# A change to a kernel

A Trainium2 kernel in raw Bass. Each change is traced through the code before it is run; then its result is given, and at the end why.

## The inputs

The reference program's inputs, by name, type and shape:

~~~text
L0_attn_x: float32 [2, 1024, 256]
L0_attn_W_key: float32 [64, 256]
L0_attn_W_value: float32 [64, 256]
L0_attn_W_output: float32 [256, 64]
L0_attn_W_shift: float32 [256, 256]
L0_attn_gate: float32 [256]
L0_attn_time_decay: float32 [64]
L0_attn_time_first: float32 [64]
L0_attn_ln_gamma: float32 [256]
L0_attn_ln_beta: float32 [256]
L0_ffn_W0: float32 [1024, 256]
L0_ffn_bias0: float32 [1024]
L0_ffn_W1: float32 [256, 1024]
L0_ffn_bias1: float32 [256]
L1_attn_Wq: float32 [256, 256]
L1_attn_bq: float32 [256]
L1_attn_Wk: float32 [256, 256]
L1_attn_bk: float32 [256]
L1_attn_Wv: float32 [256, 256]
L1_attn_bv: float32 [256]
L1_attn_Wo: float32 [256, 256]
L1_attn_bo: float32 [256]
L1_ffn_gate_w: float32 [8, 256]
L1_ffn_expert_fc1: float32 [8, 176, 256]
L1_ffn_expert_fc2: float32 [8, 176, 256]
L1_ffn_expert_proj: float32 [8, 256, 176]
L1_ffn_shared_fc1: float32 [704, 256]
L1_ffn_shared_fc2: float32 [704, 256]
L1_ffn_shared_proj: float32 [256, 704]
L1_ffn_shared_gate_w: float32 [1, 256]
~~~

## The kernel

This version passes the check below. Parts that the changes do not touch are left out, as marked.

~~~python
from contextlib import ExitStack
import math
import numpy as np
import concourse.bass as bass
from concourse import mybir
F32, F16 = mybir.dt.float32, mybir.dt.float16
ALU, ACT, AX = mybir.AluOpType, mybir.ActivationFunctionType, mybir.AxisListType
P = 128
B, T, D = 2, 1024, 256
KD = D // P
GT = 4
GW = GT * P
NG = B * T // GW
# ... lines 14 to 21 left out
H = 16
DH = D // H
TT = T // P
HH = H // 2
QH = 4
NQ = B * H // QH
VW = DH + 1
KR = 4 + 3 * DH
KM = 96
QC = T // 512
MU = QH * TT
# ... lines 33 to 63 left out
def block_kernel(nc, x_in, w_in, small_in, rows_in, ident_in, sel_in, order_in, masks_in, alibi_in, out):
    ctx = ExitStack()
    with ctx:
        def sb(name, shape, dt):
            return ctx.enter_context(nc.sbuf_tensor(name, shape, dt))
        def sem(name):
            return ctx.enter_context(nc.semaphore(name))
# ... lines 71 to 86 left out
        x = sb("x", [P, NG * GT, D], F32)
        xTh = sb("xTh", [P, KD, NG * GW], F16)
        xTl = sb("xTl", [P, KD, NG * GW], F16)
# ... lines 90 to 99 left out
        stage_raw = sb("stage", [P, NG * GT * D], F32)
# ... lines 101 to 107 left out
        hT = sb("hT", [P, FC, GW], F16)
        t16 = sb("t16", [P, 2, 2 * D], F16)
        sg = moe_part("sg", [P, 2, GW], F32)
        pr = moe_part("pr", [P, 2, GW], F32)
        u32 = moe_part("u32", [P, 2, GW], F32)
        uh = moe_part("uh", [P, 2, GW], F16)
        ul = moe_part("ul", [P, 2, GW], F16)
# ... lines 115 to 125 left out
        cT = sb("cT", [2 * NR, GW], F16)
# ... lines 127 to 132 left out
        zTh = wkv_part("zTh", [P, 2, KD, GW], F16)
        zTl = wkv_part("zTl", [P, 2, KD, GW], F16)
# ... lines 135 to 138 left out
        ka = wkv_part("ka", [P, GW], F32)
        eg = ka[:, 0:D]
        ev = wkv_part("ev", [P, GW], F32)
        kb = wkv_part("kb", [P, GW], F32)
        wkv = wkv_part("wkv", [P, GW], F32)
        decayw = wkv_part("decayw", [P, GW], F32)
        st32 = wkv_part("st32", [P, GW], F32)
        sth = wkv_part("sth", [P, GW], F16)
        stl = wkv_part("stl", [P, GW], F16)
# ... lines 148 to 153 left out
        vals = att_part("vals", [P, B * 2 * TT * HH * VW], F32)
        vals_by = vals.rearrange("p (m t h c) -> p m t h c", m=B * 2, t=TT, h=HH)
        prob_t = att_part("prob_t", [P, 2, QH * 512], F32).rearrange("p a (j c) -> p a j c", j=QH)
        rest = prob_t.rearrange("p a j c -> p (a j c)")
        p32 = rest[:, 0:2 * GW].rearrange("p (a c) -> p a c", a=2)
        psplit = rest[:, 2 * GW:4 * GW].bitcast(F16).rearrange("p (a h c) -> p a h c", a=2, h=2)
        att = stage_raw[:].rearrange("p (t d) -> p t d", d=QH * DH)
        aTh, aTl = [wh[:, i * KD * GW:(i + 1) * KD * GW].rearrange("p (k c) -> p k c", k=KD) for i in range(2)]
        o32 = t16[:].rearrange("p a b -> p (a b)").bitcast(F32)
        mxs = sb("mxs", [P, MU], F32)
        mneg = sb("mneg", [P, QC, MU // QC], F16)
        vq = hT[:, 1:1 + 2 * TT * QH * VW * 2 // GW + 1, :].rearrange("p a b -> p (a b)").bitcast(F32)[
            :, 0:2 * TT * QH * VW].rearrange("p (a t r) -> p a t r", a=2, t=TT)
        mT = hT[0:MU // QC, 0, :].rearrange("p (a h c) -> p a h c", a=2, h=QC)
# ... lines 168 to 170 left out
        low_banks = [ctx.enter_context(nc.psum_tensor(f"bank{i}", [P, 512], F32)) for i in range(2)]
        mid = ctx.enter_context(nc.psum_tensor("mid", [P, 4, 512], F32))
        bank = [low_banks[0][:], low_banks[1][:]] + [mid[:, i, :] for i in range(4)]
        ybank = ctx.enter_context(nc.psum_tensor("ybank", [P, 2, 512], F32))
        tp = bank[0].bitcast(F16).rearrange("p (k c) -> p k c", k=KD)
        order4 = order[:].unsqueeze(1).to_broadcast([P, GT, NE])
        zth_bank, ztl_bank = [[bank[i].bitcast(F16).rearrange("p (k c) -> p k c", k=KD) for i in pair]
                              for pair in ((1, 2), (3, 1))]
        y_of = [ybank, mid[:, 0:2, :]]
        ath_bank, atl_bank = [bank[i].bitcast(F16).rearrange("p (k c) -> p k c", k=KD) for i in (2, 3)]
        ya = [mid[:, 2:4, :]] * 2 + [ybank] * 2
# ... lines 182 to 190 left out
        x_done = sem("x_done")
# ... lines 192 to 201 left out
        tl_ready = sem("tl_ready")
        xTh_done = sem("xTh_done")
        xTl_done = sem("xTl_done")
# ... lines 205 to 255 left out
        qk_ready = sem("qk_ready")
# ... lines 257 to 261 left out
        scratch_done = [sem(f"scratch_done{i}") for i in range(2)]
        pos_done = sem("pos_done")
        fill_done = sem("fill_done")
        vones_done = sem("vones_done")
        vq_done = sem("vq_done")
        op_in = [sem(f"op_in{i}") for i in range(2)]
        ql_in = [sem(f"ql_in{i}") for i in range(2)]
# ... lines 269 to 288 left out
        op_dram = nc.dram_tensor("scratch_operands", [2, B * 2, KR * HH, T], F16).ap()
        RT_STEPS = 16
        def tokens(g, t=0, n=GW):
            return bass.ds(g * GW + t * P, n)
        def tiles(g, t=0, n=GT):
            return bass.ds(g * GT + t, n)
        def W(parts, col, n, rows_=P):
            return parts[0:rows_, col:col + n]
# ... lines 297 to 304 left out
        def pe_transpose_low(pe, n, ns):
            pe.wait_ge(nl_done, ns + 1)
# ... lines 307 to 311 left out
        def pe_router(pe, ns, g):
            pe.wait_ge(xTl_done, ns + 1)
            for t in range(GT):
                for i, (xs, ws) in enumerate(((xTh, wh), (xTh, wl), (xTl, wh))):
                    for k in range(KD):
                        last = nc.tensor.matmul(bank[0][:, t * NR:(t + 1) * NR], xs[:, k, tokens(g, t, P)],
                                                W(ws, O_RT + k * NR, NR), start=(i == 0 and k == 0),
# ... lines 319 to 325 left out
        def pe_ffn(pe, n, f, g, steps):
            pe.wait_ge(xTh_done, n + 1)
            def hidden(c):
                for k in range(KD):
                    for i, ws in enumerate((wh, wl)):
                        last = nc.tensor.matmul(bank[2 + c % 4], W(ws, O_W0 + k * FF + c * P, P),
                                                xTh[:, k, tokens(g)], start=(k == 0 and i == 0),
                                                stop=(k == KD - 1 and i == 1))
                last.then_inc(h_ready, 1)
            def project(c):
                pe.wait_ge(gelu_done, FC * f + c + 1)
                if c == 0:
                    pe.wait_ge(x_done, n + 1)
                    pe.wait_ge(w_low, 5)
                for t in range(GT):
                    for i, ws in enumerate((wh, wl)):
                        last = nc.tensor.matmul(ybank[:, t // 2, (t % 2) * D:(t % 2 + 1) * D],
                                                hT[:, c, t * P:(t + 1) * P], W(ws, O_W1 + c * D, D),
# ... lines 344 to 347 left out
            for c in range(FC):
# ... lines 349 to 351 left out
                for step in steps.get(c, ()):
# ... lines 353 to 355 left out
        def pe_moe(pe, n, ns, m, g, steps):
            def hidden(c):
                rows_ = P if c < MC - 1 else ML
                for off, bk in ((O_F1, bank[2 + c % 2]), (O_F2, bank[4 + c % 2])):
                    for k in range(KD):
                        for i, (ws, xs) in enumerate(((wh, xTh), (wh, xTl), (wl, xTh))):
                            last = nc.tensor.matmul(bk[0:rows_, :], W(ws, off + k * FM + c * P, rows_),
                                                    xs[:, k, tokens(g)], start=(k == 0 and i == 0),
                                                    stop=(k == KD - 1 and i == 2))
                    if off == O_F1:
# ... lines 366 to 368 left out
                nc.tensor.matmul(bank[1][0:rows_, :], sel[:, c * P:c * P + rows_], cT[:],
                                 start=True, stop=True).then_inc(C_ready, 1)
            def project(c):
                rows_ = P if c < MC - 1 else ML
                pe.wait_ge(ul_done, MC * m + c + 1)
                if c == 0:
                    pe.wait_ge(x_done, n + 1)
                for t in range(GT):
                    for i, (us, ws) in enumerate(((uh, wh), (uh, wl), (ul, wh))):
                        last = nc.tensor.matmul(ybank[:, t // 2, (t % 2) * D:(t % 2 + 1) * D],
                                                us[0:rows_, c % 2, t * P:(t + 1) * P],
                                                W(ws, O_PR + c * D, D, rows_),
# ... lines 381 to 385 left out
            pe.wait_ge(xTl_done, ns + 1)
            pe.wait_ge(cT_done, m + 1)
            for c in range(MC):
# ... lines 389 to 391 left out
                for step in steps.get(c, ()):
                    step(pe)
            project(MC - 1)
        def pe_wkv(pe, b):
# ... lines 396 to 398 left out
            pe.wait_ge(xTl_done, q + 2)
            pe.wait_ge(x_done, n + 1)
            for j in range(2):
                for t in range(GT):
                    for i, (xs, ws) in enumerate(((xTh, wh), (xTh, wl), (xTl, wh))):
                        for k in range(KD):
                            last = nc.tensor.matmul(y_of[j][:, t // 2, (t % 2) * D:(t % 2 + 1) * D],
                                                    xs[:, k, bass.ds((2 * b + 1 - j) * GW + t * P, P)],
                                                    W(ws, O_SH + k * D, D),
                                                    start=(i == 0 and k == 0), stop=(i == 2 and k == KD - 1))
                last.then_inc(sh_ready, 1)
            for parts, banks, done, ready in ((zh, zth_bank, zh_done, zth_ready), (zl, ztl_bank, zl_done, ztl_ready)):
                for j in range(2):
# ... lines 412 to 414 left out
                    for t in range(GT):
                        for k in range(KD):
                            last = nc.tensor.transpose(banks[j][:, k, t * P:(t + 1) * P],
                                                       parts[:, j, t, k * P:(k + 1) * P], ident[:])
                    last.then_inc(ready, 1)
            for j in range(2):
                pe.wait_ge(zTh_done, q + j + 1)
                pe.wait_ge(zTl_done, q + j + 1)
                for off, bk in ((O_WK, bank[4]), (O_WV, bank[5])):
                    for k in range(KD):
                        for i, (ws, zs) in enumerate(((wh, zTh), (wh, zTl), (wl, zTh))):
                            last = nc.tensor.matmul(bk[j * NST:(j + 1) * NST, :], W(ws, off + k * NST, NST),
# ... lines 427 to 429 left out
            pe.wait_ge(xTl_done, q + 2)
# ... lines 431 to 434 left out
            nc.tensor.matmul(bank[1][NST:2 * NST, 0:1], ident32[0:NST, 0:NST], st32[0:NST, GW - 1:GW],
                             start=True, stop=True).then_inc(carry_ready, 1)
            for j in range(2):
# ... lines 438 to 440 left out
                for t in range(GT):
                    for i, (ss, ws) in enumerate(((sth, wh), (sth, wl), (stl, wh))):
                        last = nc.tensor.matmul(y_of[j][:, t // 2, (t % 2) * D:(t % 2 + 1) * D],
                                                ss[rows_, t * P:(t + 1) * P], ws[rows_, O_WO:O_WO + D],
                                                start=(i == 0), stop=(i == 2))
                last.then_inc(y_ready, 1)
                if j == 0:
                    pe.wait_ge(xTl_done, q + 3)
# ... lines 449 to 455 left out
        def act_high_out(act, n, g):
            act.wait_ge(th_ready, n + 1)
            nc.scalar.copy(xTh[:, :, tokens(g)], tp).then_inc(xTh_done, 1)
# ... lines 459 to 464 left out
        def act_weights(act, r, j):
            act.wait_ge(w_in_done[j], 16 * (r + 1))
            nc.scalar.activation(wh[:, bass.ds((RING * r + j) * WCH, WCH)], stage[:, j, :], ACT.Copy,
                                 scale=WS).then_inc(w_high, 1)
        def act_ffn(act, f, steps):
            for c in range(FC):
                act.wait_ge(h_ready, FC * f + c + 1)
                nc.scalar.activation(hT[:, c, :], bank[2 + c % 4], ACT.Gelu, bias=small[:, S_B0 + c:S_B0 + c + 1],
                                     scale=1 / WS).then_inc(gelu_done, 1)
                for step in steps.get(c, ()):
                    step(act)
        def act_moe(act, m, steps):
            for c in range(MC):
                rows_ = P if c < MC - 1 else ML
                act.wait_ge(h1_ready, MC * m + c + 1)
                nc.scalar.activation(sg[0:rows_, c % 2, :], bank[2 + c % 2][0:rows_, :], ACT.Silu,
# ... lines 481 to 483 left out
                for step in steps.get(c, ()):
                    step(act)
        def act_wkv(act, b):
# ... lines 487 to 495 left out
            nc.scalar.activation(ka[:], bank[4], ACT.Exp, scale=-1 / WS).then_inc(ek_done, 1)
            act_high_out(act, n + 2, (q + 2) % NG)
# ... lines 498 to 505 left out
            act_high_out(act, n + 3, (q + 3) % NG)
# ... lines 507 to 509 left out
        def dve_moments(dve, n, g, first=False):
            dve.wait_ge(x_done, 1 if first else n - 2)
# ... lines 512 to 531 left out
        def dve_low(dve, n, ns):
            dve.wait_ge(nh_done, n + 1)
            if not isinstance(ns, int) or ns:
                dve.wait_ge(tl_ready, ns)
            nc.vector.tensor_tensor(nl[:], n32[:], nh[:], ALU.subtract).then_inc(nl_done, 1)
        def dve_low_out(dve, ns, g):
            dve.wait_ge(tl_ready, ns + 1)
            nc.vector.tensor_copy(xTl[:, :, tokens(g)], tp).then_inc(xTl_done, 1)
# ... lines 540 to 543 left out
        def dve_routes(dve, m):
# ... lines 545 to 552 left out
            step(nc.vector.tensor_scalar(lg[:], bank[0][:, 0:GT * NR].rearrange("p (t r) -> p t r", r=NR), 1 / WS,
# ... lines 554 to 587 left out
        def dve_weights(dve, r, j):
            dve.wait_ge(w_high, RING * r + j + 1)
            c = bass.ds((RING * r + j) * WCH, WCH)
            nc.vector.scalar_tensor_tensor(wl[:, c], stage[:, j, :], WS, wh[:, c], ALU.mult,
                                           ALU.subtract).then_inc(w_low, 1)
        def dve_ffn_sum(dve, n, f, g):
            dve.wait_ge(y_ready, n + 1)
            for h in range(2):
                nc.vector.scalar_tensor_tensor(t16[:, h, :].rearrange("p (t d) -> p t d", t=2),
                                               ybank[:, h, :].rearrange("p (t d) -> p t d", t=2), 1 / WS,
                                               row(R_B1, 2), ALU.mult, ALU.add).then_inc(t16_done, 1)
            for h in range(2):
                dve.wait_ge(t16_done, 2 * f + h + 1)
                xs = x[:, tiles(g, 2 * h, 2), :]
                last = nc.vector.scalar_tensor_tensor(xs, t16[:, h, :].rearrange("p (t d) -> p t d", t=2), 0.5, xs,
                                                      ALU.mult, ALU.add)
            last.then_inc(x_done, 1)
        def dve_sum(dve, n, g, factor, y=ybank):
            dve.wait_ge(y_ready, n + 1)
            for h in range(2):
                xs = x[:, tiles(g, 2 * h, 2), :]
                last = nc.vector.scalar_tensor_tensor(xs, y[:, h, :].rearrange("p (t d) -> p t d", t=2), factor, xs,
                                                      ALU.mult, ALU.add)
            last.then_inc(x_done, 1)
        def dve_moe(dve, m, steps):
            for c in range(MC):
# ... lines 614 to 616 left out
                nc.vector.tensor_tensor(pr[0:rows_, c % 2, :], bank[4 + c % 2][0:rows_, :], sg[0:rows_, c % 2, :],
                                        ALU.mult).then_inc(pr_done, 1)
                dve.wait_ge(pr_done, MC * m + c + 1)
                nc.vector.tensor_tensor(u32[0:rows_, c % 2, :], bank[1][0:rows_, :], pr[0:rows_, c % 2, :],
                                        ALU.mult).then_inc(u32_done, 1)
                for step in steps.get(c, ()):
                    step(dve)
        def dve_wkv(dve, b):
            n, q = 4 + 2 * b, 2 * b
            na, nb, ga, gb = n + 2, n + 3, (q + 2) % NG, (q + 3) % NG
# ... lines 627 to 674 left out
            nc.vector.scalar_tensor_tensor(wkv[:], bank[5], 1 / WS, ev[:], ALU.mult, ALU.mult).then_inc(wkv_done, 1)
# ... lines 676 to 680 left out
            nc.vector.tensor_tensor_scan(st32[NST:2 * NST, :], decayw[NST:2 * NST, :], wkv[NST:2 * NST, :],
                                         bank[1][NST:2 * NST, 0:1], ALU.mult, ALU.add).then_inc(st_done, 1)
# ... lines 683 to 686 left out
                if j == 0:
                    dve_skip(dve, nb, 1)
            dve_low(dve, nb, q + 3)
            for j in range(2):
                dve_sum(dve, n + j, 2 * b + j, 1 / WS, y_of[j])
            dve_low_out(dve, q + 3, gb)
        def pool_root(pool, n, src, dst, src_done, dst_done):
            pool.wait_ge(src_done, n + 1)
            nc.gpsimd.tensor_tensor(dst[:], src[:], mhalf[:], ALU.pow).then_inc(dst_done, 1)
        def pool_moe(pool, m, steps):
            for c in range(MC):
                rows_ = P if c < MC - 1 else ML
                pool.wait_ge(uh_done, MC * m + c + 1)
                nc.gpsimd.tensor_tensor(ul[0:rows_, c % 2, :], u32[0:rows_, c % 2, :], uh[0:rows_, c % 2, :],
                                        ALU.subtract).then_inc(ul_done, 1)
                for step in steps.get(c, ()):
                    step(pool)
        STEPS = [(qc, kt) for qc in reversed(range(QC)) for kt in range(4 * (qc + 1))]
        NS = len(STEPS)
        HEAVY = MU // QC
        M_SLOTS = {}
        for v in range(MU):
            slot = 2 + 28 * v // HEAVY if v < HEAVY else 31 + 17 * (v - HEAVY) // HEAVY
            M_SLOTS.setdefault(slot, []).append(v)
        M_OUT = sum(len(vs) for slot, vs in M_SLOTS.items() if slot < QH * (4 * QC + 2))
        HALF = 4 * QC
# ... lines 713 to 719 stand in the diff
                for m in range(KD):
                    o = 2 * i + m
                    if o >= 2:
# ... lines 723 to 763 stand in the diff
            last.then_inc(v_done, 1)
        PLACES = (((0, 2), (1,)), ((0, 1), (2,)))
        def sp_qkv(sp, a, b, j):
            for o in range(4):
                for part, done in ((0, ph_done), (1, pl_done)):
# ... lines 769 to 775 stand in the diff
            op = (qop, kop)[c]
            src = op_dram[c, bass.ds(i, 1), :, q * 512:(q + 1) * 512].rearrange("m (r h) n -> r (m h) n", h=HH)
            sp.dma_start(op[par][0:KR, q, :, :], src[:, par * QH:(par + 1) * QH, :]).then_inc(done, 16)
        def sp_load_upper(sp, i, par):
            sp_load(sp, i, par, 1, 1, op_in[par])
            sp_load(sp, i, par, 0, 1, op_in[par])
        def sp_load_lower(sp, i, par):
            sp_load(sp, i, par, 1, 0, op_in[par])
            sp_load(sp, i, par, 0, 0, ql_in[par])
        def block_of(v):
            return v % HEAVY // GT, GT * (QC - 1 - v // HEAVY) + v % GT
        def pe_max_block(pe, u, par, v):
            j, qt = block_of(v)
            pe.wait_ge(mx_done, MU * u + v + 1)
            dst = mid[:, 2 * (v % 2):2 * (v % 2) + 2, :]
            n = (qt + 1) * P
            for q in range(-(-n // 512)):
                w = min(512, n - q * 512)
                nc.tensor.matmul(dst[:, q, 0:w], qop[par][0:KM, qt // GT, j, (qt % GT) * P:(qt % GT + 1) * P],
                                 kop[par][0:KM, q, j, 0:w], start=True, stop=False, skip_group_check=True)
            nc.tensor.matmul(dst[:, qt // 4, (qt % 4) * P:(qt % 4 + 1) * P], ident[:], masks[:, 0, :],
                             start=False, stop=True, skip_group_check=True).then_inc(s_ready, 1)
        def dve_max_block(dve, u, v):
            qt = block_of(v)[1]
            dve.wait_ge(s_ready, MU * u + v + 1)
            flat = mid[:, 2 * (v % 2):2 * (v % 2) + 2, :].rearrange("p a b -> p (a b)")
            nc.vector.tensor_reduce(mxs[:, v:v + 1], flat[:, 0:(qt + 1) * P], AX.X, ALU.max).then_inc(mx_done, 1)
        def dve_max_end(dve, u, h):
            dve.wait_ge(mx_done, MU * u + (h + 1) * HEAVY + 2)
            if not isinstance(u, int) or u:
                dve.wait_ge(mt_ready, 2 * u - 1 + h)
            nc.vector.tensor_scalar(mneg[:, h, :], mxs[:, h * HEAVY:(h + 1) * HEAVY], -1.0, None,
                                    ALU.mult).then_inc(mneg_done, 1)
        def pe_max_end(pe, u, h):
# ... lines 810 to 815 left out
            nc.tensor.transpose(ybank[0:HEAVY, 1, 0:P // 2].bitcast(F16), mneg[:, h, :], ident[:]).then_inc(mt_ready, 1)
        def act_max_end(act, u, par, h):
            act.wait_ge(mt_ready, 2 * u + h + 1)
            nc.scalar.copy(mT[:, par, h, :], ybank[0:HEAVY, 1, 0:P // 2].bitcast(F16)).then_inc(mT_done, 1)
# ... lines 820 to 823 left out
        def pe_scores(pe, u, par, s, j):
# ... lines 825 to 829 left out
            last = nc.tensor.matmul(bank[e % 2][:, c0:512],
# ... lines 831 to 833 left out
            if diag:
                last = nc.tensor.matmul(bank[e % 2][:, c0:c0 + P], ident[:], masks[:, 1, :], start=False, stop=True,
                                        skip_group_check=True)
            last.then_inc(st_ready, 1)
        def act_exp(act, u, s):
            c0 = span(s)
            act.wait_ge(pv_done, NS * u + s + 1)
            for j in range(QH):
                e = QH * s + j
                act.wait_ge(st_ready, QH * NS * u + e + 1)
                nc.scalar.activation(prob_t[:, s % 2, j, c0:512], bank[e % 2][:, c0:512], ACT.Exp,
                                     scale=1 / SS).then_inc(exp_done, 1)
        def pe_values(pe, u, par, s):
# ... lines 847 to 849 left out
            for j in range(QH):
                last = nc.tensor.matmul(ybank[32 * j:32 * j + VW, 0, c0:512],
                                        vq[:, par, kt, j * VW:(j + 1) * VW],
# ... lines 853 to 855 left out
        def act_out(act, u, i):
            act.wait_ge(pv_done, NS * u + (HALF, NS)[i] + 2)
            nc.scalar.copy(o32, ybank[:, 0, :]).then_inc(o32_done, 1)
        def pe_out(pe, u, i):
            pe.wait_ge(o32_done, 2 * u + i + 1)
            for t in range(GT):
                last = nc.tensor.transpose(ybank[:, 1, t * P:(t + 1) * P], o32[:, t * P:(t + 1) * P], ident32[:])
            last.then_inc(ot_ready, 1)
        def dve_out(dve, u, i):
            dve.wait_ge(ot_ready, 2 * u + i + 1)
            ot = ybank[:, 1, :].rearrange("p (t j c) -> p t j c", t=GT, j=QH)
            nc.vector.reciprocal(rec[:], ot[:, :, :, DH]).then_inc(rec_done, 1)
            dve.wait_ge(rec_done, 2 * u + i + 1)
            dst = att[:, bass.ds(u * TT + (QC - 1 - i) * GT, GT), :].rearrange("p t (j c) -> p t j c", j=QH)
            nc.vector.tensor_tensor(dst, ot[:, :, :, 0:DH], rec[:].unsqueeze(3).to_broadcast([P, GT, QH, DH]),
                                    ALU.mult).then_inc(att_done, 1)
        def pe_unit(pe, u, par, i, nxt=True, steps={}):
            pe.wait_ge(vq_done, u + 1)
            pe.wait_ge(m_in[par][0], 16 * (i + 1))
            for s in range(NS):
                if s == HALF:
                    pe.wait_ge(m_in[par][1], 16 * (i + 1))
                for j in range(QH):
                    pe_scores(pe, u, par, s, j)
                    for v in M_SLOTS.get(QH * s + j, ()) if nxt else ():
                        if v == 0:
                            pe.wait_ge(op_in[1 - par], 48 * (i + par + 1))
                        if v == HEAVY:
                            pe.wait_ge(ql_in[1 - par], 16 * (i + par + 1))
                        pe_max_block(pe, u + 1, 1 - par, v)
# ... lines 886 to 894 left out
                for step in steps.get(s, ()):
# ... lines 896 to 899 left out
        def act_unit(act, u, par, nxt=True, steps={}):
            for s in range(NS):
                act_exp(act, u, s)
                for step in steps.get(s, ()):
# ... lines 904 to 911 left out
        def dve_unit(dve, u, nxt=True):
            if nxt:
                for v in range(HEAVY):
                    dve_max_block(dve, u + 1, v)
                dve_max_end(dve, u + 1, 0)
                for v in range(HEAVY, M_OUT):
                    dve_max_block(dve, u + 1, v)
            dve_out(dve, u, 0)
            if nxt:
                for v in range(M_OUT, MU):
                    dve_max_block(dve, u + 1, v)
# ... lines 923 to 940 left out
        def pe_att_project(pe, a):
            pe.wait_ge(aTh_done, a + 1)
            pe.wait_ge(aTl_done, a + 1)
            pe.wait_ge(x_done, 17 + a)
            for t in range(GT):
                for j, (xs, ws) in enumerate(((aTh, wh), (aTh, wl), (aTl, wh))):
                    for k in range(KD):
                        last = nc.tensor.matmul(ya[a][:, t // 2, (t % 2) * D:(t % 2 + 1) * D], xs[:, k, t * P:(t + 1) * P],
                                                W(ws, O_AO + k * D, D), start=(j == 0 and k == 0),
                                                stop=(j == 2 and k == KD - 1))
            last.then_inc(y_ready, 1)
        def att_rows(b, j):
            return att[:, bass.ds(b * (H // QH) * TT, H // QH * TT), :].rearrange(
                "p (q t) c -> p t q c", t=TT)[:, j * GT:(j + 1) * GT, :, :]
        def quads(v):
            return v[:].rearrange("p t (q c) -> p t q c", c=QH * DH)
        def act_att_high(act, a):
            act.wait_ge(att_done, 2 * NQ // B * (a // 2 + 1) + 1)
# ... lines 959 to 979 left out
        def dve_att_sum(dve, a):
            dve.wait_ge(y_ready, 17 + a)
            if a:
                dve.wait_ge(x_done, 17 + a)
# ... lines 984 to 989 left out
            xs = x[:, tiles(a), :]
            nc.vector.tensor_tensor(xs, xs, n32[:], ALU.add).then_inc(x_done, 1)
        SPLIT = {4: 0, 8: 4, 12: 6, 16: 10, 20: 14}
        def moe_prepare(parts, at):
            return {at + c: [step] for c, step in parts.items()}
        def merged(*lists):
            out = {}
            for steps in lists:
                for c, todo in steps.items():
                    out.setdefault(c, []).extend(todo)
            return out
        def pe_next(n, ns):
            return {3: lambda e: pe_transpose_high(e, n), 5: lambda e: pe_transpose_low(e, n, ns)}
        def act_next(n, g):
            return {1: lambda e: act_round(e, n), 3: lambda e: act_high_out(e, n, g)}
        def dve_next(n, ns, g):
            return {0: lambda e: dve_moments(e, n, g), 1: lambda e: dve_scale(e, n, g),
                    2: lambda e: dve_low(e, n, ns), 5: lambda e: dve_low_out(e, ns, g)}
        def pool_next(n):
            return {0: lambda e: pool_root(e, n, ve, rstd, ve_done, rstd_done)}
        LAST_AT = [1 + 5 * k for k in range(NG - 1)]
        block = ctx.enter_context(nc.Block())
        @block.sync
        def _(sp):
            for j in range(RING):
                sp.dma_start(stage[:, j, :], w_in[:, j * WCH:(j + 1) * WCH]).then_inc(w_in_done[j], 16)
            sp.dma_start(rows[:], rows_in).then_inc(const_done, 16)
            sp.dma_start(sel[:], sel_in).then_inc(const_done, 16)
            sp.dma_start(order[:], order_in).then_inc(const_done, 16)
            sp.dma_start(masks[:], masks_in).then_inc(const_done, 16)
            with sp.Fori(1, NWG) as r:
# ... lines 1021 to 1040 stand in the diff
                for par in range(2):
                    u = 2 * i + par
                    sp.wait_ge(st_ready, QH * (NS * u + HALF))
                    sp_load_upper(sp, i + 1, par)
                    sp_max_row(sp, u + 1, 1 - par, 0)
                    sp.wait_ge(st_ready, QH * NS * (u + 1))
                    sp_load_lower(sp, i + 1, par)
                    sp_max_row(sp, u + 1, 1 - par, 1)
            sp_max_row(sp, NQ - 1, 1, 0)
            sp_max_row(sp, NQ - 1, 1, 1)
            for g in range(NG):
                sp.wait_ge(x_done, 22 + g)
                sp.dma_start(out[g * GW:(g + 1) * GW, :].rearrange("(t p) d -> p t d", p=P),
                             x[:, g * GT:(g + 1) * GT, :]).then_inc(out_done, 16)
            sp.wait_ge(out_done, 16 * NG)
        @block.gpsimd
        def _(pool):
            nc.gpsimd.memset(mhalf[:], -0.5).then_inc(pool_set, 1)
            pool.wait_ge(pool_set, 1)
            with pool.Fori(0, 6) as n:
                pool_root(pool, n, ve, rstd, ve_done, rstd_done)
            with pool.Fori(0, B) as b:
                for j in range(2):
                    pool.wait_ge(zve_done, 2 * b + j + 1)
                    nc.gpsimd.tensor_tensor(zrstd[:, j, :], zve[:, j, :], mhalf[:], ALU.pow).then_inc(zrstd_done, 1)
                for j in range(2):
                    pool_root(pool, 6 + 2 * b + j, ve, rstd, ve_done, rstd_done)
            with pool.Fori(10, 13) as n:
                pool_root(pool, n, ve, rstd, ve_done, rstd_done)
            with pool.Fori(0, NG - 1) as g:
                pool_moe(pool, g, moe_prepare(pool_next(13 + g), 1))
            pool_moe(pool, NG - 1, merged(*[moe_prepare(pool_next(16 + k), at) for k, at in enumerate(LAST_AT)]))
            pool.wait_ge(x_done, 17)
            pool_root(pool, 19, ve, rstd, ve_done, rstd_done)
            nc.gpsimd.memset(kop[0], 1.0).then_inc(fill_done, 1)
            nc.gpsimd.memset(qop[0], 0.0).then_inc(fill_done, 1)
            def pool_values(i, par):
                nc.gpsimd.tensor_copy(vq[:, par, :, :],
                                      vals_by[:, bass.ds(i, 1), :, par * QH:(par + 1) * QH, :].rearrange(
                                          "p m t h c -> p (m t) (h c)")).then_inc(vq_done, 1)
            pool.wait_ge(v_done, NG + 1)
            nc.gpsimd.memset(kop[1], 1.0).then_inc(fill_done, 1)
            nc.gpsimd.memset(qop[1], 0.0).then_inc(fill_done, 1)
            pool.wait_ge(vones_done, 1)
            for par in range(2):
                pool_values(0, par)
            with pool.Fori(0, NQ // 2 - 1) as i:
# ... lines 1088 to 1091 left out
            with pool.Fori(0, NG - 1) as g:
                pool_moe(pool, NG + g, moe_prepare(pool_next(21 + g), 1))
            pool_moe(pool, 2 * NG - 1, {})
        @block.tensor
        def _(pe):
            pe.sem_inc(pv_done, 2)
            pe.wait_ge(early_done, 2 * 16)
            pe_transpose_high(pe, 0)
            pe.wait_ge(w_low, 3)
            with pe.Fori(0, NG - 1) as g:
                pe_ffn(pe, g, g, g, {5: [lambda e: pe_transpose_high(e, g + 1)]})
            def pe_second_high(pe):
                pe.wait_ge(xTl_done, 1)
                pe_transpose_high(pe, 5)
            pe_ffn(pe, 3, 3, 3, {4: [lambda e: pe_transpose_high(e, 4)], 5: [lambda e: pe_transpose_low(e, 4, 0)],
                                 7: [pe_second_high]})
            pe_transpose_low(pe, 5, 1)
            with pe.Fori(0, B) as b:
                pe_wkv(pe, b)
            pe.wait_ge(xTl_done, SPLIT[12])
            with pe.Fori(0, 2) as g:
                pe_ffn(pe, 8 + g, 4 + g, g, {5: [lambda e: pe_transpose_high(e, 10 + g)]})
            pe_ffn(pe, 10, 6, 2, {5: [lambda e: pe_transpose_high(e, 12)],
                                  7: [lambda e: pe_transpose_low(e, 12, SPLIT[12])]})
            pe_ffn(pe, 11, 7, 3, {0: [lambda e: pe_router(e, SPLIT[12], 0)], 7: [lambda e: pe_transpose_routes(e, 0)]})
            pe.wait_ge(const_done, 4 * 16)
            def pe_moe_layer(n0, m0, last):
                s0 = SPLIT[n0]
                with pe.Fori(0, NG - 1) as g:
                    pe_moe(pe, n0 + g, s0 + g, m0 + g, g, merged(
                        moe_prepare(pe_next(n0 + g + 1, s0 + g + 1), 1),
                        {8: [lambda e: pe_router(e, s0 + g + 1, g + 1)],
                         14: [lambda e: pe_transpose_routes(e, m0 + g + 1)]}))
# ... lines 1125 to 1141 stand in the diff
                pe_unit(pe, 2 * i, 0, i)
                pe_unit(pe, 2 * i + 1, 1, i)
            pe_unit(pe, NQ - 2, 0, NQ // 2 - 1)
            pe_unit(pe, NQ - 1, 1, NQ // 2 - 1, nxt=False, steps={
                1: [lambda e: pe_att_high(e, 0)], 2: [lambda e: pe_att_low(e, 0)], 3: [lambda e: pe_att_project(e, 0)],
                5: [lambda e: pe_att_high(e, 1)], 6: [lambda e: pe_att_low(e, 1)], 7: [lambda e: pe_att_project(e, 1)]})
            pe_transpose_high(pe, 20)
            pe_transpose_low(pe, 20, SPLIT[20])
            pe_router(pe, SPLIT[20], 0)
            pe_att_high(pe, 2)
            pe_att_low(pe, 2)
            pe_att_project(pe, 2)
            pe_att_high(pe, 3)
            pe_att_low(pe, 3)
            pe_transpose_routes(pe, NG)
            pe_att_project(pe, 3)
            pe_moe_layer(20, NG, {})
        @block.scalar
        def _(act):
            def load_rows(g, done):
                act.dma_start(x[:, g * GT:(g + 1) * GT, :],
                              x_in[g * GW:(g + 1) * GW, :].rearrange("(t p) d -> p t d", p=P)).then_inc(done, 16)
            load_rows(0, x0_in_done)
            act.dma_start(ident[:], ident_in).then_inc(early_done, 16)
            act.dma_start(small[:], small_in).then_inc(early_done, 16)
            for g in range(1, NG):
# ... lines 1168 to 1176 left out
            def act_next_weights(r):
                return {c: [lambda e, j=j: act_weights(e, r, j)] for j, c in enumerate((0, 2, 4, 6))}
            with act.Fori(0, NG - 1) as g:
                act_ffn(act, g, merged(act_next_weights(g + 1), {
                    3: [lambda e: act_round(e, g + 1)], 6: [lambda e: act_high_out(e, g + 1, g + 1)]}))
            act.wait_ge(const_done, 4 * 16)
            nc.scalar.activation(eg, rows[:, R_G, :], ACT.Exp, scale=-1.0).then_inc(act_set, 1)
            nc.scalar.activation(decay[:], small[:, S_LW:S_LW + 1], ACT.Exp).then_inc(act_set, 1)
            nc.scalar.activation(nu[:], small[:, S_U:S_U + 1], ACT.Exp).then_inc(act_set, 1)
            nc.scalar.activation(bq4[:], small[:, S_BQ:S_BQ + KD], ACT.Copy, scale=SS / math.sqrt(DH)).then_inc(act_set, 1)
            nc.scalar.copy(ident32[:], ident[:]).then_inc(act_set, 1)
            act_ffn(act, 3, merged(act_next_weights(4), {
                2: [lambda e: act_round(e, 4)], 4: [lambda e: act_high_out(e, 4, 0)],
                5: [lambda e: act_round(e, 5)], 7: [lambda e: act_high_out(e, 5, 1)]}))
            act.wait_ge(set_done, 4)
            with act.Fori(0, B) as b:
                act_wkv(act, b)
            with act.Fori(0, 2) as g:
                act_ffn(act, g + 4, {3: [lambda e: act_round(e, g + 10)], 6: [lambda e: act_high_out(e, g + 10, g + 2)]})
            act_ffn(act, 6, {3: [lambda e: act_round(e, 12)], 6: [lambda e: act_high_out(e, 12, 0)]})
            act_ffn(act, 7, {3: [lambda e: act_exp_routes(e, 0)], 7: [lambda e: act_routes_out(e, 0)]})
            def act_moe_layer(n0, m0, last):
                with act.Fori(0, NG - 1) as g:
                    act_moe(act, m0 + g, merged(
                        moe_prepare(act_next(n0 + g + 1, g + 1), 1),
                        {8: [lambda e: act_exp_routes(e, m0 + g + 1)],
# ... lines 1203 to 1211 stand in the diff
                act_unit(act, 2 * i, 0)
                act_unit(act, 2 * i + 1, 1)
            act_unit(act, NQ - 2, 0)
            act_att_high(act, 0)
            act_unit(act, NQ - 1, 1, nxt=False, steps={
                1: [lambda e: act_att_out(e, 0)], 3: [lambda e: act_att_high(e, 1)], 5: [lambda e: act_att_out(e, 1)],
                8: [lambda e: act_round(e, 20)]})
            act_high_out(act, 20, 0)
            act.wait_ge(nl_done, SPLIT[20] + 1)
            act_att_high(act, 2)
            act_att_out(act, 2)
            act_exp_routes(act, NG)
            act_att_high(act, 3)
            act_att_out(act, 3)
            act_routes_out(act, NG)
            act_moe_layer(20, NG, {})
        @block.vector
        def _(dve):
            nc.vector.memset(decayw[:], 1.0).then_inc(set_done, 1)
            dve.sem_inc(x_done, 1)
            dve.sem_inc(mx_done, 2)
            dve.sem_inc(pl_done, 2)
            dve.sem_inc(v_done, 1)
            dve.sem_inc(att_done, 1)
            dve.wait_ge(x0_in_done, 16)
            dve_normalise(dve, 0, 0, first=True)
            for j in range(RING):
                dve_weights(dve, 0, j)
            dve.wait_ge(x_in_done, 16 * (NG - 1))
            dve.wait_ge(const_done, 4 * 16)
            with dve.Fori(0, NG - 1) as g:
# ... lines 1243 to 1270 left out
            dve_skip(dve, 5, 1)
            dve_low(dve, 5, 1)
            dve_ffn_sum(dve, 3, 3, 3)
            dve_low_out(dve, 1, 1)
            with dve.Fori(0, B) as b:
                dve_wkv(dve, b)
            dve.wait_ge(R_done, 6)
            with dve.Fori(0, 2) as g:
                dve_normalise(dve, g + 10, g + 2)
                dve_ffn_sum(dve, 8 + g, 4 + g, g)
            dve_normalise(dve, 12, 0)
            dve_low(dve, 12, SPLIT[12])
            dve_low_out(dve, SPLIT[12], 0)
            dve_ffn_sum(dve, 10, 6, 2)
            dve_routes(dve, 0)
            dve_ffn_sum(dve, 11, 7, 3)
            def dve_moe_layer(n0, m0, last):
                s0 = SPLIT[n0]
                with dve.Fori(0, NG - 1) as g:
                    dve_moe(dve, m0 + g, merged(
                        moe_prepare(dve_next(n0 + g + 1, s0 + g + 1, g + 1), 1),
                        {8: [lambda e: dve_routes(e, m0 + g + 1)]}))
                    dve_sum(dve, n0 + g, g, 0.5 / (WS * US))
                dve_moe(dve, m0 + NG - 1, last)
                dve_sum(dve, n0 + NG - 1, NG - 1, 0.5 / (WS * US))
# ... lines 1296 to 1310 stand in the diff
                dve_unit(dve, 2 * i + 1)
            dve_unit(dve, NQ - 2)
            for a in range(2):
                dve_att_low(dve, a)
                dve_att_out(dve, a)
                dve_att_sum(dve, a)
            dve.wait_ge(x_done, 19)
            dve_normalise(dve, 20, 0)
            dve.wait_ge(atl_ready, 2)
            dve_low(dve, 20, SPLIT[20])
            dve_unit(dve, NQ - 1, nxt=False)
            dve_low_out(dve, SPLIT[20], 0)
            dve_att_low(dve, 2)
            dve_att_out(dve, 2)
            dve_routes(dve, NG)
            dve_att_sum(dve, 2)
            dve_att_low(dve, 3)
            dve_att_out(dve, 3)
            dve_att_sum(dve, 3)
            dve_moe_layer(20, NG, {})
def packed(i):
    def cols(w, chunks):
        return w.reshape(chunks, P, -1).transpose(1, 0, 2).reshape(P, -1)
    by_dim = np.arange(D).reshape(2, HH, DH).transpose(0, 2, 1).reshape(D)
    fc1 = np.concatenate([i["L1_ffn_expert_fc1"].reshape(NE * FE, D), i["L1_ffn_shared_fc1"]], 0).T
# ... lines 1336 to 1368 left out
    scaled = np.tile(slopes, B).astype(np.float64) * SS
# ... lines 1370 to 1372 left out
    alibi = np.zeros((2, 4, B * H, T), np.float16)
# ... lines 1374 to 1377 left out
    alibi = alibi.reshape(2, 4, 2 * B, HH, T).transpose(0, 2, 1, 3, 4).reshape(2, 2 * B, 4 * HH, T)
    return {"x": i["L0_attn_x"].reshape(B * T, D), "w": w, "small": small, "rows": rows, "ident": ident, "sel": sel,
            "order": order, "masks": masks, "alibi": alibi}
def kernel(**inputs):
# ... lines 1382 to 1384 left out
    arrays = {f"in_{k}": np.ascontiguousarray(v) for k, v in packed(inputs).items()}
    args = [nc.dram_tensor(k, a.shape, mybir.dt.from_np(a.dtype), kind="ExternalInput").ap() for k, a in arrays.items()]
    out = nc.dram_tensor("out_x", (B * T, D), F32, kind="ExternalOutput").ap()
    block_kernel(nc, *args, out)
    r = run_bass_kernel_spmd(nc, [arrays], core_ids=[0])
    return r.results[0]["out_x"].reshape(B, T, D)
~~~

## The check

Each version is built for the chip and then run in the instruction-level simulator with its race detector on. The run must end, and the outputs must be finite and agree with the reference within bounds. A version can fail by a data race, a semaphore race, a deadlock, NaN or inf, wrong values, a read of memory that it has not written, or a refusal by the build. The simulator fills memory that was never written with NaN and refuses most reads of bytes that still belong to an earlier tile. The race detector takes semaphore waits and drains, with what follows from them, as order. Queue order serves between TensorE's matmuls and transposes, except in the row-tile case below; on another engine it does not order a compute instruction's write after an earlier compute instruction's read, whatever the distance. It also counts as data races, when nothing orders them, two engines on one PSUM bank and 32-partition quadrant, reads included; two matmuls from different row tiles of one tiling mode into one bank and quadrant; and two Pool instructions in which different Q7 cores both read or both write the same 16 partitions, the cores being counted from each operand's start partition. A wait on an engine's compute instruction covers its earlier compute instructions. Most reads of SBUF or PSUM bytes last written under another tensor's name are refused, padding included.

## Change 1, to the kernel above

~~~diff
--- before.py
+++ after.py
@@ -713,7 +713,22 @@
         def span(s):
             qc, kt = STEPS[s]
             return max(0, kt * P - qc * 512)
-        def pe_qkv(pe, n, ns, a, g):
+        QKV_M = {}
+        for v in range(MU):
+            QKV_M.setdefault(GT + 2 + 9 * v // MU, []).append(v)
+        QKV_M = {k - GT - 1: vs for k, vs in QKV_M.items()}
+        def blocks_after(a, o):
+            return QKV_M.get(5 * (a - NG // B) + o, ())
+        def pe_qkv_blocks(pe, a, o):
+            for v in blocks_after(a, o):
+                if v == 0:
+                    pe.wait_ge(op_in[0], 48)
+                if v == HEAVY:
+                    pe.wait_ge(ql_in[0], 16)
+                pe_max_block(pe, 0, 0, v)
+        def pe_qkv(pe, a):
+            n, ns = 16 + a, SPLIT[16] + a
+            banks = [bank[2], bank[3]] if a < NG // B else [bank[0], bank[1]]
             pe.wait_ge(xTh_done, n + 1)
             pe.wait_ge(xTl_done, ns + 1)
             for i, off in enumerate((O_AQ, O_AK)):
@@ -723,41 +738,48 @@
                         pe.wait_ge(p32_done, 4 * a + o - 1)
                     for k in range(KD):
                         for j, (ws, xs) in enumerate(((wh, xTh), (wh, xTl), (wl, xTh))):
-                            last = nc.tensor.matmul(bank[2 + o % 2], W(ws, off + k * D + m * P, P),
-                                                    xs[:, k, tokens(g)], start=(k == 0 and j == 0),
+                            last = nc.tensor.matmul(banks[o % 2], W(ws, off + k * D + m * P, P),
+                                                    xs[:, k, tokens(a)], start=(k == 0 and j == 0),
                                                     stop=(k == KD - 1 and j == 2))
                     last.then_inc(qk_ready, 1)
+                    pe_qkv_blocks(pe, a, o)
             pe.wait_ge(p32_done, 4 * a + 4)
             pe.wait_ge(v_done, a + 1)
             for t in range(GT):
                 for j, (xs, ws) in enumerate(((xTh, wh), (xTh, wl), (xTl, wh))):
                     for k in range(KD):
-                        last = nc.tensor.matmul(ybank[:, t // 2, (t % 2) * D:(t % 2 + 1) * D], xs[:, k, tokens(g, t, P)],
+                        last = nc.tensor.matmul(ybank[:, t // 2, (t % 2) * D:(t % 2 + 1) * D], xs[:, k, tokens(a, t, P)],
                                                 W(ws, O_AV + k * D, D), start=(j == 0 and k == 0),
                                                 stop=(j == 2 and k == KD - 1))
             last.then_inc(v_ready, 1)
+            pe_qkv_blocks(pe, a, 4)
         def act_qkv(act, a):
             for o in range(4):
                 act.wait_ge(qk_ready, 4 * a + o + 1)
                 act.wait_ge(pl_done, 4 * a + o + 1)
                 q = o < 2
                 m = o % 2
-                nc.scalar.activation(p32[:, o % 2, :], bank[2 + o % 2], ACT.Identity,
+                nc.scalar.activation(p32[:, o % 2, :], bank[(2 if a < NG // B else 0) + o % 2], ACT.Identity,
                                      bias=bq4[:, m:m + 1] if q else small[:, S_BK + m:S_BK + m + 1],
                                      scale=SS / math.sqrt(DH) / WS if q else 1 / WS).then_inc(p32_done, 1)
                 act.wait_ge(p32_done, 4 * a + o + 1)
                 act.wait_ge(scratch_done[o % 2], 48 * (2 * a + o // 2 + 1))
                 nc.scalar.copy(psplit[:, o % 2, 0, :], p32[:, o % 2, :]).then_inc(ph_done, 1)
-        def dve_qkv(dve, a, b, j):
+        def dve_qkv(dve, a):
+            b, j = a // 2, a % 2
             for o in range(4):
+                for v in blocks_after(a, o):
+                    dve_max_block(dve, 0, v)
                 dve.wait_ge(ph_done, 4 * a + o + 1)
                 nc.vector.tensor_tensor(psplit[:, o % 2, 1, :], p32[:, o % 2, :], psplit[:, o % 2, 0, :],
                                         ALU.subtract).then_inc(pl_done, 1)
+            for v in blocks_after(a, 4):
+                dve_max_block(dve, 0, v)
             dve.wait_ge(v_ready, a + 1)
             for t in range(GT):
                 for m in range(2):
                     last = nc.vector.scalar_tensor_tensor(
-                        vals_by[:, bass.ds(2 * b + m, 1), j * GT + t, :, 0:DH].rearrange("p m h c -> p (m h) c"),
+                        vals_by[:, 2 * b + m:2 * b + m + 1, j * GT + t, :, 0:DH].rearrange("p m h c -> p (m h) c"),
                         ybank[:, t // 2, (t % 2) * D + m * P:(t % 2) * D + (m + 1) * P].rearrange(
                             "p (h c) -> p h c", h=HH), 1 / WS,
                         rows[:, R_BV, m * P:(m + 1) * P].rearrange("p (h c) -> p h c", h=HH), ALU.mult, ALU.add)
@@ -769,7 +791,7 @@
                     sp.wait_ge(done, 4 * a + o + 1 + 2 * part)
                     for place in PLACES[o // 2][part]:
                         row0 = (4 + place * DH) * HH
-                        dst = op_dram[o // 2, bass.ds(2 * b + o % 2, 1), row0:row0 + P, j * GW:(j + 1) * GW]
+                        dst = op_dram[o // 2, 2 * b + o % 2:2 * b + o % 2 + 1, row0:row0 + P, j * GW:(j + 1) * GW]
                         sp.dma_start(dst.rearrange("m r n -> r (m n)"),
                                      psplit[:, o % 2, part, :]).then_inc(scratch_done[o % 2], 16)
         def sp_load(sp, i, par, c, q, done):
@@ -1021,20 +1043,24 @@
                 for j in range(RING):
                     sp.wait_ge(w_low, RING * r + j - (RING - 1))
                     sp.dma_start(stage[:, j, :], w_in[:, bass.ds((RING * r + j) * WCH, WCH)]).then_inc(w_in_done[j], 16)
-            sp.wait_ge(x_done, 17)
             for c in range(2):
                 sp.dma_start(op_dram[c, :, 0:4 * HH, :], alibi_in[c]).then_inc(pos_done, 16)
                 sp.sem_inc(scratch_done[c], 48)
-            with sp.Fori(0, B) as b:
+            sp.wait_ge(pos_done, 32)
+            for b in range(B):
                 for j in range(2):
                     sp_qkv(sp, 2 * b + j, b, j)
-            sp.wait_ge(pos_done, 32)
+                if b == 0:
+                    for par in range(2):
+                        sp.wait_ge(scratch_done[par], 48 * (2 * NG // B + 1))
+                    sp.wait_ge(fill_done, 2)
+                    sp_load_upper(sp, 0, 0)
+                    sp_load_lower(sp, 0, 0)
             for par in range(2):
                 sp.wait_ge(scratch_done[par], 48 * (2 * NG + 1))
-            for par in range(2):
-                sp.wait_ge(fill_done, 2 * par + 2)
-                sp_load_upper(sp, 0, par)
-                sp_load_lower(sp, 0, par)
+            sp.wait_ge(fill_done, 4)
+            sp_load_upper(sp, 0, 1)
+            sp_load_lower(sp, 0, 1)
             sp_max_row(sp, 0, 0, 0)
             sp_max_row(sp, 0, 0, 1)
             with sp.Fori(0, NQ // 2 - 1) as i:
@@ -1125,17 +1151,14 @@
                 pe_moe(pe, n0 + NG - 1, s0 + NG - 1, m0 + NG - 1, NG - 1, last)
             pe_moe_layer(12, 0, merged(*[moe_prepare(pe_next(16 + k, SPLIT[16] + k), at)
                                          for k, at in enumerate(LAST_AT)]))
-            pe.wait_ge(xTl_done, SPLIT[16] + 3)
+            pe.wait_ge(x_done, 17)
+            pe_qkv(pe, 0)
             pe_transpose_high(pe, 19)
+            pe_qkv(pe, 1)
             pe_transpose_low(pe, 19, SPLIT[16] + 3)
-            pe.wait_ge(x_done, 17)
-            with pe.Fori(0, NG) as g:
-                pe_qkv(pe, 16 + g, SPLIT[16] + g, g, g)
+            pe_qkv(pe, 2)
+            pe_qkv(pe, 3)
             pe.wait_ge(v_done, NG + 1)
-            pe.wait_ge(op_in[0], 48)
-            pe.wait_ge(ql_in[0], 16)
-            for v in range(MU):
-                pe_max_block(pe, 0, 0, v)
             pe_max_end(pe, 0, 0)
             pe.wait_ge(vones_done, 1)
             with pe.Fori(0, NQ // 2 - 1) as i:
@@ -1203,9 +1226,10 @@
                          MC - 1: [lambda e: act_routes_out(e, m0 + g + 1)]}))
                 act_moe(act, m0 + NG - 1, last)
             act_moe_layer(12, 0, merged(*[moe_prepare(act_next(16 + k, k), at) for k, at in enumerate(LAST_AT)]))
+            act_qkv(act, 0)
             act_round(act, 19)
             act_high_out(act, 19, 3)
-            with act.Fori(0, NG) as a:
+            for a in range(1, NG):
                 act_qkv(act, a)
             act_max_end(act, 0, 0, 0)
             with act.Fori(0, NQ // 2 - 1) as i:
@@ -1296,15 +1320,14 @@
             dve_moe_layer(12, 0, merged(*[moe_prepare(dve_next(16 + k, SPLIT[16] + k, k), at)
                                           for k, at in enumerate(LAST_AT)]))
             dve_normalise(dve, 19, 3)
+            nc.vector.memset(vals.rearrange("p (r c) -> p r c", c=VW)[:, :, DH:VW], 1.0).then_inc(vones_done, 1)
+            dve_qkv(dve, 0)
             dve_low(dve, 19, SPLIT[16] + 3)
+            dve_qkv(dve, 1)
             dve_low_out(dve, SPLIT[16] + 3, 3)
-            nc.vector.memset(vals.rearrange("p (r c) -> p r c", c=VW)[:, :, DH:VW], 1.0).then_inc(vones_done, 1)
-            with dve.Fori(0, B) as b:
-                for j in range(2):
-                    dve_qkv(dve, 2 * b + j, b, j)
+            dve_qkv(dve, 2)
+            dve_qkv(dve, 3)
             for h in range(2):
-                for v in range(h * HEAVY, (h + 1) * HEAVY):
-                    dve_max_block(dve, 0, v)
                 dve_max_end(dve, 0, h)
             with dve.Fori(0, NQ // 2 - 1) as i:
                 dve_unit(dve, 2 * i)
~~~

### Trace

1. The diff, in order.
- New `QKV_M`, `blocks_after` and `pe_qkv_blocks` spread the 32 max blocks of unit 0 over the QKV passes. They touch `mid` (banks 2 to 5), `s_ready`, `mx_done`, `op_in[0]`, `ql_in[0]`.
- `pe_qkv` takes its output banks by `a`: banks 2, 3 for a = 0, 1 and banks 0, 1 for a = 2, 3.
- `act_qkv` reads the matching banks; `dve_qkv` takes the max reductions in between, and its `vals_by` indices become static.
- `sp_qkv` uses a static DRAM slice.
- SP: `x_done` 17 removed, `pos_done` moved earlier, operand loads for parity 0 placed after b = 0.
- PE tail: `x_done` 17, `pe_qkv(0)`, transpose high 19, `pe_qkv(1)`, transpose low 19, `pe_qkv(2)`, `pe_qkv(3)`; the `xTl_done` 13 wait and the trailing block loop removed.
- ACT: `act_qkv(0)` before round and high-out 19.
- DVE: the ones memset is earlier; low 19 and low-out 19 are interleaved with `dve_qkv`.

2. Constants: NG = 4, B = 2, MU = 32, HEAVY = 16, so NG // B = 2. The `QKV_M` key is 6 + 9v//32 − 5, which runs from 1 to 9. Values: key 1 holds v 0–3, key 2 holds 4–7, key 3 holds 8–10, key 4 holds 11–14, key 5 holds 15–17, key 6 holds 18–21, key 7 holds 22–24, key 8 holds 25–28, key 9 holds 29–31. `blocks_after` looks up 5(a−2)+o. For a = 0, 1 the index is −10 to −1 and finds nothing. For a = 2 it is 0 to 4 and for a = 3 it is 5 to 9. All 32 blocks occur once, in order, on both PE and DVE.

3. Are the loads of `op_in[0]` and `ql_in[0]` reached? PE needs them at v = 0 (a = 2, after o = 1) and at v = 16 (a = 3, o = 0). SP waits `scratch_done` ≥ 48·5 = 240. Each a posts two groups of three DMAs per semaphore, 96, plus the initial 48: 48 + 2·96 = 240 after a = 1. Those need only a = 0, 1 work. `fill_done` 2 comes from Pool after `x_done` 17 and root 19, with no dependence on QKV. No cycle here. Heads of unit 0 belong to m = 0, that is batch 0, written by a = 0 and 1, so the contents are complete.

4. Does the DVE order block PE? DVE for a = 2, o = 1 reduces v 0–3 and then waits for `ph_done` 10. PE issues the o = 1 matmuls, then blocks 0–3, needing `mx_done` v+1 with 2 preset; DVE supplies these. ACT's p32 for o = 1 needs `qk_ready` 10 and `pl_done` 10, where 2 is preset: 2 + 8 = 10 already after a = 1. PE at o = 2 waits `p32_done` 9, given by o = 0. It moves on.

5. Banks 2 to 5 for the first blocks: `p32_done` 8 at the end of `pe_qkv(1)`'s QK part covers ACT's reads of banks 2 and 3. The reads of banks 4 and 5 belong to the MoE layer, before `x_done` 17. Closed.

6. The removed `pe.wait_ge(xTl_done, SPLIT[16] + 3)`, value 13, guarded transpose high 19 into `tp` (bank 0) against the low-out of group 18. Now PE first waits `x_done` 17. `dve_sum` of the last MoE group posts it after the low-outs merged in its `dve_moe`, and a wait on an engine's compute instruction covers its earlier compute instructions. Closed by that line.

7. Bank 0 again, since it has a new writer. `tp = bank[0].bitcast(F16)`, [P, 2, 512] fp16, fills all 2 KiB of bank 0. Its accesses now run: transpose high 19 (PE writes), `act_high_out(19)` (ACT reads), transpose low 19 (PE writes, `tl_ready` to 14), `dve_low_out(dve, 13, 3)` (DVE reads after `tl_ready` 14, `xTl_done` to 14), then `pe_qkv(2)`, whose `banks` are `[bank[0], bank[1]]`.
High 19 read against low 19 write: between them PE runs `pe_qkv(1)`, which waits `p32_done` 8; ACT posts that after `act_high_out`, which precedes `act_qkv(1)` in its stream. Covered.

8. Does anything order the DVE read of low 19 before the first matmul of `pe_qkv(2)` into bank 0? With a = 2: n = 18, ns = 10 + 2 = 12. Its waits are `pe.wait_ge(xTh_done, n + 1)` = 19 and `pe.wait_ge(xTl_done, ns + 1)` = 13. The low-out of group 19 makes `xTl_done` 14, not 13; 13 was reached by group 18's low-out, during the MoE layer. `if o >= 2` keeps the `p32_done` wait away from o = 0. The diff prints the head of `pe_qkv` without a gap, so no further wait stands there. The first wait for 14 is in `pe_qkv(3)`.

9. Could an earlier PE wait cover it indirectly? The DVE read itself waits for `tl_ready` 14, posted by PE's last transpose just before `pe_qkv(2)`. Any wait PE performed before that transpose cannot cover a read which follows it. The body of `pe_transpose_low` has five lines left out. A wait at its end on its own consumer would be needed; the printed `pe_router` starts with `pe.wait_ge(xTl_done, ns + 1)` for that very purpose before writing bank 0, and the seeding of this protection is by the caller. So the transposes post `tl_ready`, DVE begins `nc.vector.tensor_copy(xTl[:, :, tokens(g)], tp)`, and PE begins `matmul(bank[0], ...)` with `start=True` on all four quadrants.

10. Nature of the fault: PE write and DVE read of the same bytes, unordered. The Trainium skill's PSUM page says a TensorE write with a VectorE read in one bank and 32-partition quadrant raises a collision, and colliding readers return wrong data. Earlier the loop wrote banks 2 and 3, so this wait value was enough then.

11. The remaining places. Banks 0 and 1 between o = 0 and o = 2 are held by `p32_done`; from a = 2 to a = 3 by `p32_done` 4a + 4. `ybank` for a = 1 waits `v_done` 2, with one preset and one from a = 0. Bank 1's last reader in MoE lies before `x_done` 17. The memset of `vals` follows `dve_normalise(19)`, whose first wait is `x_done` 17, after the last MoE projection. The alibi DMAs write DRAM rows 0–31 and the QKV stores start at row 32, with loads after `pos_done` 32. None of these opens.

12. Weighing: schedule counts and data coverage hold, and no deadlock was found. The unordered pair in bank 0, `dve_low_out` of group 19 against the o = 0 matmuls of `pe_qkv(2)`, exists on every schedule because no printed semaphore joins them. The forecast is a data race reported on bank 0.

Verdict before the run: it fails with a data race (chance of passing: 6 in 100).

### Result

The version failed with a data race.

~~~text
PsumBankConflict: PSUM bank conflict (core 0): DVE READ(bank0) and the earlier PE WRITE(bank0) both use PSUM bank 0, partitions 0-31, and nothing orders them: the earlier instruction is PE instruction #3212 and engine DVE is only synchronized with PE instructions through #3206.
Prior Instruction I-3041 :  PE Matmult out=[dt.float32@bank0_set:[[512, 128], [1, 512]]] in=[dt.float16@xTh_set+3072:[[4096, 128], [1, 512]], dt.float16@wl_set+18208:[[20000, 128], [1, 128]]] start_tensor_calc=False stop_tensor_calc=True tile_size=(128, 128) tile_position=(0, 0)  update:S[qk_ready]++1
Current Instruction I-9045 : DVE TensorCopy wait:S[tl_ready]>=14 out=[dt.float16@xTl_set+1536:[[4096, 128], [2048, 2], [1, 512]]] in=[dt.float16@bank0_set:[[1024, 128], [1, 1024]]]  update:S[xTl_done]++1
~~~

## Trying a fix

Step 8 already found this fault. PE #3212 is the sixth `pe_qkv(2)` matmul into bank 0; `tl_ready` 14 carries DVE only through #3206. A repair can make PE wait for `xTl_done` 14; placed before `pe_qkv(pe, 2)`, it covers all six matmuls.

~~~diff
--- before.py
+++ after.py
@@ -1157,4 +1157,5 @@
             pe_qkv(pe, 1)
             pe_transpose_low(pe, 19, SPLIT[16] + 3)
+            pe.wait_ge(xTl_done, SPLIT[16] + 4)
             pe_qkv(pe, 2)
             pe_qkv(pe, 3)
~~~

`xTl_done` 14 is posted by the very copy that reads bank 0, so every matmul of `pe_qkv(2)` now follows it. The copy needs only `tl_ready` 14 and `dve_qkv(1)`, whose `v_ready` 2 PE posted earlier, so no cycle arises. The pass for group 1 must stay above this wait, and does. The remaining risk is a second fault behind the first, in aliased buffers whose declarations are left out; the printed orders and counts show none. Chance of passing: 88 in 100.

The patched version passed the check.

The run confirms that a wait for `xTl_done` 14 before `pe_qkv(pe, 2)` removes the conflict; the patched version was not run on a chip. The patch cures the fault and gives up the overlap of the first matmuls of `pe_qkv(2)` with the low-out copy and with what DVE still has to do of `dve_qkv(1)` before that copy. The same wait under a test for a = 2 at the head of `pe_qkv` would also serve.

## Why change 1 failed

A wait protects a bank from its last reader only if what it waits for is ordered after that read, as the reader's own increment is. Before the change the pass for group 18 wrote `bank[2 + o % 2]`, which `tp` does not share, so a count reached by that group's low-out sufficed.

A chip would be harmed: the code overwrites bytes still to be read, and the Trainium skill's PSUM page says a TensorE write beside a VectorE read in one bank and quadrant raises `PSUM_COLLISION` and spoils the read.

The trace in hindsight. Step 8 decided it: the waits of `pe_qkv(2)` stop one short of the count that the low-out of group 19 posts. Step 7 supplied the sequence of accesses to bank 0. Both hold.

Step 9 left a doubt over the left-out lines of `pe_transpose_low`. The message settles it, since it finds the two accesses unordered. The closures of steps 3 to 6 and 11 agree with the patched version, which keeps the block spreading and the early loads, does not put the removed waits back, and passed.

To carry over. When a matmul output is moved to a PSUM bank that also serves as transpose scratch, check that its first write is ordered after the scratch's last reader, for instance by a wait for the count which that reader posts, since a wait value that sufficed for the old bank may be one short.
